# A change to a kernel

A Trainium2 kernel in raw Bass for eight cores. Each change is traced through the code before it is run; then its result is given, and at the end why.

## The inputs

From the reference program:

~~~python
kernel_name = 'mk_seq_postln_d1_jaxref_r8_698a29'
_drawn_inputs = setup_inputs
def setup_inputs(seed: int=0):
    np.random.seed(seed)
    _w = jnp.asarray
    def _L0_attn_setup():
        import jax, jax.numpy as jnp
        import numpy as np
        B, L = (4, 256)
        D_MODEL, D_INNER, D_STATE, DT_RANK, D_CONV = (128, 256, 16, 64, 4)
        key = jax.random.key(seed)
        ks = jax.random.split(key, 10)
        s = lambda k, shape, sc: jax.random.normal(k, shape, dtype=jnp.float32) * sc
        return {'x': s(ks[0], (B, L, D_MODEL), 1.0), 'W_in': s(ks[1], (2 * D_INNER, D_MODEL), D_MODEL ** (-0.5)), 'conv_w': s(ks[2], (D_INNER, D_CONV), D_CONV ** (-0.5)), 'conv_b': s(ks[3], (D_INNER,), 0.02), 'A_log': jnp.log(jnp.arange(1, D_STATE + 1, dtype=jnp.float32)), 'D': jnp.ones((D_INNER,), dtype=jnp.float32), 'W_x': s(ks[4], (DT_RANK + 2 * D_STATE, D_INNER), D_INNER ** (-0.5)), 'W_dt': s(ks[5], (D_INNER, DT_RANK), DT_RANK ** (-0.5)), 'b_dt': s(ks[6], (D_INNER,), 0.02) - 4.0, 'W_out': s(ks[7], (D_MODEL, D_INNER), D_INNER ** (-0.5))}
    _L0_attn_in = _L0_attn_setup()
    def _L0_ffn_setup():
        import jax, jax.numpy as jnp
        import numpy as np
        E = 8
        K = 2
        D = 128
        P = 512
        key = jax.random.key(seed)
        ks = jax.random.split(key, 8)
        s = lambda fan_in: 1.0 / np.sqrt(fan_in)
        x = jax.random.normal(ks[0], (2, 256, D), dtype=jnp.float32)
        W1 = jax.random.normal(ks[1], (E, D, P), dtype=jnp.float32) * s(D)
        b1 = jax.random.normal(ks[2], (E, P), dtype=jnp.float32) * 0.01
        W2 = jax.random.normal(ks[3], (E, P, D), dtype=jnp.float32) * s(P)
        b2 = jax.random.normal(ks[4], (E, D), dtype=jnp.float32) * 0.01
        Wr = jax.random.normal(ks[5], (D, E), dtype=jnp.float32) * s(D)
        br = jax.random.normal(ks[6], (E,), dtype=jnp.float32) * 0.01
        return {'x': x, 'W1': W1, 'b1': b1, 'W2': W2, 'b2': b2, 'Wr': Wr, 'br': br}
    _L0_ffn_in = _L0_ffn_setup()
    _d = {'L0_attn_x': _L0_attn_in['x'], 'L0_attn_W_in': _L0_attn_in['W_in'], 'L0_attn_conv_w': _L0_attn_in['conv_w'], 'L0_attn_conv_b': _L0_attn_in['conv_b'], 'L0_attn_A_log': _L0_attn_in['A_log'], 'L0_attn_D': _L0_attn_in['D'], 'L0_attn_W_x': _L0_attn_in['W_x'], 'L0_attn_W_dt': _L0_attn_in['W_dt'], 'L0_attn_b_dt': _L0_attn_in['b_dt'], 'L0_attn_W_out': _L0_attn_in['W_out'], 'L0_ffn_W1': _L0_ffn_in['W1'], 'L0_ffn_b1': _L0_ffn_in['b1'], 'L0_ffn_W2': _L0_ffn_in['W2'], 'L0_ffn_b2': _L0_ffn_in['b2'], 'L0_ffn_Wr': _L0_ffn_in['Wr'], 'L0_ffn_br': _L0_ffn_in['br']}
    _x0 = _d['L0_attn_x']
    _d['L0_attn_x'] = jax.random.normal(jax.random.fold_in(jax.random.key(seed), 1), (4, 1024, 128), dtype=_x0.dtype)
    del _x0
    return _d
def setup_inputs(seed=0):
    import zlib
    import numpy as np
    out = dict(_drawn_inputs(seed))
    spreads = {'L0_attn_D': (1.0, 0.2)}
    factors = {'L0_attn_b_dt': 64.0,
     'L0_ffn_b1': 8.0,
     'L0_ffn_b2': 8.0,
     'L0_attn_W_x': 8.0,
     'L0_attn_W_dt': 8.0,
     'L0_attn_A_log': 8.0}
    for name, (base, spread) in spreads.items():
        noise = np.random.default_rng([zlib.crc32(name.encode()), seed]).standard_normal(out[name].shape)
        drawn = base * np.exp(spread * noise) if base else spread * noise
        out[name] = jnp.asarray(drawn.astype(out[name].dtype))
    for name, factor in factors.items():
        out[name] = (out[name] * factor).astype(out[name].dtype)
    return out
~~~

## The kernel

This version passes the check below. Parts that the changes do not touch are left out, as marked.

~~~python
from contextlib import ExitStack
import numpy as np
import concourse.bass as bass
# ... lines 4 to 19 stand in the diff
    DI = wdt_in.shape[1]
    DH = DI // P
    RK = wdt_in.shape[0] - 1
    NS = (P - RK) // 4
    NE, PF = 2 * w1_in.shape[0], w1_in.shape[3]
    NC = PF // P
    TILES = HALF // P
    CHUNKS = 2
    TC = HALF // CHUNKS
    NT = TC // P
    TAPS = 4
    assert DM == P and DH == 2 and RK == 64 and NS == 16 and NE == 8 and NC == 4 and HALF == 512 and TILES == 4
# ... lines 32 to 38 left out
    NP = NS // 2
    PAIRS = CHUNKS * NP
    EF_RING, ABAR_RING, RING = 5, 6, 2
    Q = P // 2
    DG = DI // Q
    PAIR = DG * TC
    EXPERTS_HELD = 4
    HIDDEN = EXPERTS_HELD * NC
# ... lines 47 to 51 left out
    def sb(name, shape, dt=F32, scope=ctx):
        return scope.enter_context(nc.sbuf_tensor(name, shape, dt))
    def ps(name, shape):
        return ctx.enter_context(nc.psum_tensor(name, shape, F32))
    def sem(name):
        return ctx.enter_context(nc.semaphore(name))
    with ctx:
        mats = sb("mats", [P, 2 * DH + 2, P])
        wx, wout, ident, later_t = mats[:, 0:DH], mats[:, DH:2 * DH], mats[:, 2 * DH], mats[:, 2 * DH + 1]
        ones = sb("ones", [P, P])
        select = sb("select", [P, 2 * NS, Q], F32R)
        fold, turn_pick, d_diag = sb("fold", [P, Q]), sb("turn_pick", [P, 2]), sb("d_diag", [P, DH, P])
        w_in = sb("w_in", [P, 2 * DI])
        wdt = sb("wdt", [RK + 1, DI])
        vec = sb("vec", [P, NV])
        conv_w = vec[:, at["conv_w"]].rearrange("p (h k) -> p h k", h=DH)
        conv_b, d_skip, b1, b2, wr, br, alog, flag = (
            vec[:, at[n]] for n in ("conv_b", "d", "b1", "b2", "wr", "br", "alog", "flag"))
        a_exp, a_neg = sb("a_exp", [P, NS + NP]), sb("a_neg", [P, NS + NP])
        wr_hi, wr_lo = sb("wr_hi", [P, NE], F32R), sb("wr_lo", [P, NE], F32R)
# ... lines 72 to 75 left out
        x_sb = sb("x_sb", [P, TOKENS])
        xs_m = sb("xs_m", [P, DH, HALF])
        gate = sb("gate", [P, DH, HALF])
        bc_parts = sb("bc_parts", [P, HALF], F32R)
        b_warm = sb("b_warm", [P, TILES, NS, 2])
        u_w = sb("u_w", [P, TILES, DI])
        dt_both, u_both = sb("dt_both", [P, DG, HALF]), sb("u_both", [P, DG, HALF])
        h = [sb(f"h{i}", [P, DG, TC]) for i in range(RING)]
        hc = [sb(f"hc{i}", [P, DG, TC]) for i in range(RING)]
# ... lines 85 to 101 left out
        w2 = sb("w2", [P, NE, NC, DM], scope=before_ctx)
        hidden = sb("hidden", [P, HIDDEN, TC], scope=before_ctx)
        ef_room = [sb(f"ef{i}", [P, PAIR], scope=before_ctx) for i in range(EF_RING)]
        abar = sb("abar", [P, ABAR_RING, PAIR], scope=before_ctx)
        before_ctx.close()
        w2_lo = sb("w2_lo", [P, NE, NC, DM], F32R)
        hidden_lo_ring = sb("hidden_lo", [P, HIDDEN, TC], F32R)
        w2_hi_room = [sb(f"w2_hi{i}", [P, PAIR], F32R) for i in range(EF_RING)]
# ... lines 110 to 127 stand in the diff
        dt_late = h[0][:].rearrange("p g t -> p (g t)")[:, 0:DI]
        warmup = ef_room[0][:]
        w2_hi = [w[:, 0:2 * PF].rearrange("p (e c d) -> p e c d", e=2, c=NC) for w in w2_hi_room[0:NE // 2]]
        hidden_hi = hidden_hi_room[:, 0:EXPERTS_HELD, 0:NC * TC].rearrange("p e (c t) -> p e c t", c=NC)
        hidden_of, hidden_lo = (ring[:].rearrange("p (e c) t -> p e c t", c=NC) for ring in (hidden, hidden_lo_ring))
# ... lines 133 to 142 stand in the diff
        ysum_bank = banks[6]
        wide = banks[4:6]
        y_of = [(banks[7], banks[1])[e % 2] for e in range(NE)] + [(banks[7], banks[1], banks[2], banks[3])[e % 4] for e in range(NE)]
        attn_bank = [(banks[7], banks[0])[c][:, 0:TC] for c in range(CHUNKS)]
        x1t_bank = [(banks[1], banks[2])[c][:, 0:TC] for c in range(CHUNKS)]
        score_bank = [(banks[7], banks[3])[c][:, 0:NT * NE] for c in range(CHUNKS)]
        route_bank = [(banks[1], banks[3])[c][0:NE, 0:TC] for c in range(CHUNKS)]
        sum_bank = [(banks[6], banks[0])[c][:, 0:TC] for c in range(CHUNKS)]
        route_dram = nc.dram_tensor("route_scratch", (CHUNKS, NE, TC), F32, kind="Internal").ap()
        w_xr_loaded, w_z_loaded = sem("w_xr_loaded"), sem("w_z_loaded")
# ... lines 153 to 160 stand in the diff
        xr_ready, conv_begun, conv_step, tail_step = sem("xr_ready"), sem("conv_begun"), sem("conv_step"), sem("tail_step")
        xs_ready, z_ready, gate_ready = sem("xs_ready"), sem("z_ready"), sem("gate_ready")
# ... lines 163 to 174 stand in the diff
        h0_copied, b_warm_cleared = sem("h0_copied"), sem("b_warm_cleared")
        ef_read = sem("ef_read")
        gated, attn_ready = sem("gated"), sem("attn_ready")
        ln1_step, ln1_pow, ln1_done = sem("ln1_step"), sem("ln1_pow"), sem("ln1_done")
        ln2_step, ln2_pow, ln2_done = sem("ln2_step"), sem("ln2_pow"), sem("ln2_done")
        x1t_ready, x1t_hi_done, x1t_lo_done = sem("x1t_ready"), sem("x1t_hi_done"), sem("x1t_lo_done")
        score_ready, router_step, router_exp, route_turned, route_copied = (
            sem("score_ready"), sem("router_step"), sem("router_exp"), sem("route_turned"), sem("route_copied"))
        route_stored = sem("route_stored")
        weight_loaded = [sem(f"weight_loaded{i}") for i in range(4)]
        w1_hi_done, w1_split = sem("w1_hi_done"), sem("w1_split")
        w2_hi_done, w2_split = sem("w2_hi_done"), sem("w2_split")
# ... lines 187 to 198 left out
        def hidden_room_free(engine, e, j):
            if e >= EXPERTS_HELD:
                engine.wait_ge(y_ready, NE + e - EXPERTS_HELD + 1)
            elif (e, j) == (0, 0):
# ... lines 203 to 206 left out
            else:
                engine.wait_ge(hidden_hi_dve, HI_ON_DVE.index((e, j)) + 1)
        def tokens(c):
# ... lines 210 to 217 stand in the diff
        @block.sync
        def _(sp):
            sp.dma_start(w_in[:, 0:DI], w_in_in[0]).then_inc(w_xr_loaded, 16)
            sp.dma_start(x_sb[:, 0:HALF], xt[0]).then_inc(xw_loaded, 16)
            sp.dma_start(x_sb[:, HALF:TOKENS], xt[1]).then_inc(xm_loaded, 16)
            sp.dma_start(mats[:], mats_in).then_inc(mats_loaded, 16)
            sp.dma_start(w_in[:, DI:2 * DI], w_in_in[1]).then_inc(w_z_loaded, 16)
# ... lines 225 to 254 stand in the diff
                sp.dma_start(route_dram[c], route_rows[:]).then_inc(route_stored, 16)
                sp.wait_ge(route_stored, 16 * (c + 1))
                for k in range(4):
                    if c > 0:
                        sp.wait_ge(y_taken, NE * (c - 1) + 2 * k + 2)
                    sp.dma_start(weight[:, 2 * k:2 * k + 2, :],
                                 route_dram[c, 2 * k:2 * k + 2].partition_broadcast(P)).then_inc(weight_loaded[k], 16)
                if c > 0:
                    sp.wait_ge(ln2_done, c)
                    sp.dma_start(out[(c - 1) * TC:c * TC].rearrange("(t p) c -> p t c", p=P),
                                 x1[:, tiles(c - 1), :]).then_inc(out_stored, 16)
            sp.wait_ge(ln2_done, CHUNKS)
# ... lines 267 to 270 left out
        def _(pool):
# ... lines 272 to 276 left out
            pool.memset(b_warm[:], 0.0).then_inc(b_warm_cleared, 1)
            def over_partitions(rows):
                return rows.unsqueeze(2).to_broadcast([P, 2 * NS, Q])
            pool.wait_ge(mats_loaded, 16)
            pool.tensor_tensor(select[:], over_partitions(ident[:, RK:RK + 2 * NS]), over_partitions(ident[:, RK + 2 * NS:P]),
                               ALU.add).then_inc(select_set, 1)
            def rest_of_w1(k):
                two = slice(2 * k, 2 * k + 2)
# ... lines 285 to 307 stand in the diff
                pool.tensor_tensor(r[:], v[:], minus_half[:], ALU.pow).then_inc(done, 1)
            def route_exp(c):
                pool.wait_ge(router_step, ROUTER_STEPS * c + 3)
                pool.tensor_tensor(e_below[:], euler[:], below[:], ALU.pow).then_inc(router_exp, 1)
            def add_expert(c, e):
# ... lines 313 to 315 left out
                pool.tensor_tensor(total[c % 2][:], total[c % 2][:], weighted[e % 2][:], ALU.add).then_inc(ffn_added, 1)
# ... lines 317 to 351 left out
        def _(act):
            act.dma_start(vec[:], vec_in).then_inc(vec_loaded, 16)
            act.preload_act_table(ACT.Silu)
            def conv_begin(k):
# ... lines 356 to 358 left out
                act.activation(dst[:, i, :], xr_bank[k], ACT.Identity, bias=conv_b[:, i:i + 1],
                               scale=conv_w[:, i, TAPS - 1:TAPS]).then_inc(conv_begun, 1)
            def silu_x(k):
                dst = xs_w if k < DH else xs_m[:]
                act.wait_ge(conv_step, (TAPS - 1) * (k + 1))
                act.activation(dst[:, k % DH, :], dst[:, k % DH, :], ACT.Silu).then_inc(xs_ready, 1)
            def round_w1(k):
                act.wait_ge(w1_loaded[k], 16)
                act.copy(w1_hi[:, 2 * k:2 * k + 2], w1_raw[:, 2 * k:2 * k + 2]).then_inc(w1_hi_done, 1)
# ... lines 368 to 433 stand in the diff
                elif n >= ABAR_RING:
                    act.wait_ge(scan_done, n - ABAR_RING + 1)
                act.activation(abar_of[n], dt_both[:, :, tokens(c)], ACT.Exp,
                               scale=a_neg[:, NS + k:NS + k + 1]).then_inc(abar_ready, 1)
            def copy_h0_rows(k):
                act.wait_ge(ef_read, 2 * k + 2)
                if k > 1:
                    act.wait_ge(h0_turned, k - 1)
                act.copy(h0_rows[k % 2][:], h0_rows_bank[k % 2]).then_inc(h0_copied, 1)
            def carry_out(k):
                act.wait_ge(scan_done, k + 1)
                act.copy(carry[1][:, k, :], h[k % RING][:, :, TC - 1]).then_inc(carried, 1)
            def carry_in(k):
# ... lines 447 to 475 stand in the diff
                    round_w1({4: 1, 6: 2, 7: 3}[k])
            for n in range(NP + 1, PAIRS - 2):
                decay(n)
                if n == NP + 1:
                    carry_out(NP - 1)
            decay(PAIRS - 2)
            decay(PAIRS - 1)
            def x1_hi(c):
# ... lines 484 to 486 left out
                act.copy(x1t_hi[:], x1t_bank[c]).then_inc(x1t_hi_done, 1)
# ... lines 488 to 497 left out
            def gelus(c):
                for pair in range(NE * NC // 2):
# ... lines 500 to 503 left out
                    G, E = NE * NC // 2 * c + pair, NE * c + 2 * pair // NC
# ... lines 505 to 509 left out
                    for j in range(2):
                        ins = act.activation(hidden[:, (2 * G + j) % HIDDEN, :], wide[G % 2][:, j * TC:(j + 1) * TC],
# ... lines 512 to 524 left out
        def _(dve):
# ... lines 526 to 529 left out
            def conv_tails():
                for back in range(1, TAPS):
                    for k in range(DH, 2 * DH):
# ... lines 533 to 535 left out
                        dve.scalar_tensor_tensor(out=xs_m[:, i, 0:back], in0=xr_bank[i][:, HALF - back:HALF], scalar=tap,
                                                 in1=xs_m[:, i, 0:back], op0=ALU.mult, op1=ALU.add).then_inc(tail_step, 1)
            def conv_taps(k):
                dst = xs_w if k < DH else xs_m[:]
                i = k % DH
                done = (TAPS - 1) * k
                dve.wait_ge(conv_begun, k + 1)
                if k >= DH:
                    dve.wait_ge(tail_step, (TAPS - 1) * DH)
                for back in range(1, TAPS):
                    tap = conv_w[:, i, TAPS - 1 - back:TAPS - back]
                    if back > 1:
                        dve.wait_ge(conv_step, done)
                    ins = dve.scalar_tensor_tensor(out=dst[:, i, back:HALF], in0=xr_bank[k][:, 0:HALF - back], scalar=tap,
# ... lines 550 to 622 stand in the diff
                c, k = divmod(n, NP)
                dve.wait_ge(drive_done, n + 1)
                dve.wait_ge(abar_ready, n + 1)
                dve.wait_ge(*((carry_ready, k + 1) if c == 0 else (carried, k + 1)))
                if n >= RING:
                    dve.wait_ge(hc_done, n - RING + 1)
                    dve.wait_ge(carried, min(n - RING + 1, NP))
                for g in range(DG):
                    ins = dve.tensor_tensor_scan(h[n % RING][:, g], abar_of[n][:, g], drive[:, g],
                                                 carry[c][:, k, g:g + 1], ALU.mult, ALU.add)
                ins.then_inc(scan_done, 1)
            def times_c(n):
# ... lines 635 to 639 left out
                dve.tensor_tensor(hc[n % RING][:], h[n % RING][:], over_groups(c_rows), ALU.mult).then_inc(hc_done, 1)
# ... lines 641 to 656 left out
            def normalise(c, bank, powered, mv, r, done):
                dve.wait_ge(powered, c + 1)
                for i in range(NT):
                    ins = dve.tensor_scalar(x1[:, c * NT + i, :], bank[:, i * P:(i + 1) * P], mv[:, i, 0:1], r[:, i:i + 1],
# ... lines 661 to 710 left out
            def weigh(c, e):
                E = NE * c + e
# ... lines 713 to 720 left out
            def split_hidden(e):
# ... lines 722 to 726 left out
                for j in range(2):
                    if (e, j) in LO_ON_DVE:
                        hidden_rounded(dve, e, j)
                        dve.tensor_tensor(half_of(hidden_lo, e, j), half_of(hidden_of, e, j), half_of(hidden_hi, e, j).bitcast(F32),
                                          ALU.subtract).then_inc(hidden_lo_dve, 1)
# ... lines 732 to 737 left out
                dve.wait_ge(attn_ready, c + 1)
                statistics(c, attn_bank[c], stats, meanvar, vareps, ln1_step)
            def norm1_end(c):
# ... lines 741 to 746 stand in the diff
            gate_y(0)
            scan(8)
            norm1_begin(0)
# ... lines 750 to 800 left out
        def _(pe):
# ... lines 802 to 806 left out
            for k in range(2 * DH):
                i, side = k % DH, k // DH
                if k == DH:
                    pe.wait_ge(xm_loaded, 16)
                pe.matmul(xr_bank[k], w_in[:, i * P:(i + 1) * P], x_sb[:, side * HALF:(side + 1) * HALF], start=True,
                          stop=True).then_inc(xr_ready, 1)
            def gate_in(i):
                pe.matmul(z_bank[i], w_in[:, DI + i * P:DI + (i + 1) * P], x_sb[:, HALF:TOKENS], start=True,
                          stop=True).then_inc(z_ready, 1)
            def project_warm(i):
                pe.wait_ge(xs_ready, i + 1)
                return pe.matmul(xdbl_bank[0:RK, :], wx[:, i, 0:RK], xs_w[:, i, :], start=(i == 0), stop=(i == DH - 1))
# ... lines 819 to 836 stand in the diff
            for t in reversed(range(TILES)):
                ins = pe.matmul(vw_bank[:, t, :], dt_rank_w[:, t * P:(t + 1) * P], wdt[:], start=True, stop=True)
# ... lines 839 to 869 stand in the diff
                for i in range(DH):
                    pe.matmul(ysum_bank[:, i * TC:(i + 1) * TC], d_diag[:, i, :], xs_m[:, i, tokens(c)], start=(i == 0),
                              stop=False)
            def sum_pair(n):
                pe.wait_ge(hc_done, n + 1)
                for g in range(DG):
                    i, q = divmod(g, 2)
                    ins = pe.matmul(ysum_bank[q * Q:(q + 1) * Q, i * TC:(i + 1) * TC], fold[:], hc[n % RING][:, g, :],
                                    start=False, stop=(n % NP == NP - 1 and i == DH - 1))
                ins.then_inc(hc_summed, 1)
            def spread(bank, row, n, ready):
                c = n // NP
                pe.matmul(bank, select[RK:P, row:row + 2].rearrange("p r q -> p (r q)"),
# ... lines 883 to 891 stand in the diff
            def rows_of_c(n):
                pe.wait_ge(drive_done, n + 1)
                if n > 0:
                    pe.wait_ge(hc_done, n)
                spread(c_rows, NS + 2 * (n % NP), n, c_ready)
# ... lines 897 to 900 left out
            def start_state(s):
                k, j = divmod(s, 2)
                if j == 0 and k >= 2:
                    pe.wait_ge(carry_ready, k - 1)
                if s == 0:
                    pe.wait_ge(warm_copied, 2)
# ... lines 907 to 913 stand in the diff
            def turn_states(k):
                if k == 0:
                    pe.wait_ge(picks_set, 2)
                pe.wait_ge(h0_copied, k + 1)
                for g in range(DG):
                    for j in range(2):
                        ins = pe.matmul(h0_turn_bank[k % 2][j * Q:(j + 1) * Q, g:g + 1], h0_rows[k % 2][:, g * Q:(g + 1) * Q],
                                        turn_pick[:, j:j + 1], start=True, stop=True)
                ins.then_inc(h0_turned, 1)
# ... lines 923 to 930 left out
            def out_projection(c):
                pe.wait_ge(gated, c + 1)
                for t in range(NT):
                    for i in range(DH):
                        ins = pe.matmul(attn_bank[c][:, t * P:(t + 1) * P], gated_y[:, i, t * P:(t + 1) * P], wout[:, i, :],
                                        start=False, stop=(t == NT - 1 and i == DH - 1))
                ins.then_inc(attn_ready, 1)
            def x1_turn(c):
                pe.wait_ge(ln1_done, c + 1)
                for t in range(NT):
                    ins = pe.transpose(x1t_bank[c][:, t * P:(t + 1) * P], x1[:, c * NT + t, :], ident)
# ... lines 942 to 948 left out
            def scores(c):
                pe.wait_ge(x1t_lo_done, c + 1)
                if c == 0:
                    pe.wait_ge(wr_split, 2)
                for t in range(NT):
                    w = slice(t * P, (t + 1) * P)
                    ins = split_product(score_bank[c][:, t * NE:(t + 1) * NE], x1t_hi[:, w], x1t_lo[:, w], wr_hi[:], wr_lo[:])
                ins.then_inc(score_ready, 1)
            def first_layer(c, e):
                for k in range(0, NC, 2):
                    G = (NE * NC * c + NC * e + k) // 2
                    if c == 0 and e % 2 == 0 and k == 0:
                        pe.wait_ge(w1_split, e // 2 + 1)
# ... lines 962 to 968 stand in the diff
                        w = slice((k + j) * P, (k + j + 1) * P)
                        ins = split_product(wide[G % 2][:, j * TC:(j + 1) * TC], w1_hi[:, e, w], w1_lo[:, e, w], x1t_hi[:],
                                            x1t_lo[:], rhs_lo_ready=(x1t_lo_done, c + 1) if e + k + j == 0 else None)
                    ins.then_inc(w1_ready, 1)
            def second_layer(c, e):
                E = NE * c + e
# ... lines 975 to 986 left out
                if c > 0:
                    pe.wait_ge(w2_split, e // 2 + 1)
                    for k in range(NC):
                        if k % 2 == 0:
                            half = e, k // 2
# ... lines 992 to 995 left out
                        i, hi, lo = e % (EXPERTS_HELD), w2_hi[e // 2][:, e % 2, k, :], w2_lo[:, e, k, :]
                        ins = split_product(y_of[E][:, 0:TC], hi, lo, hidden_hi[:, i, k], hidden_lo[:, i, k], k == 0, k == NC - 1)
                    ins.then_inc(y_ready, 1)
                    return
                for k in range(NC):
                    if k % 2 == 0:
                        pe.wait_ge(gelu_done, (NC * E + k) // 2 + 1)
                    ins = pe.matmul(y_of[E][:, 0:TC], w2[:, e, k, :], hidden[:, (NC * E + k) % HIDDEN, :], start=(k == 0),
                                    stop=(k == NC - 1))
                ins.then_inc(y_ready, 1)
            def route_turn(c):
                pe.wait_ge(router_step, ROUTER_STEPS * (c + 1))
                for t in range(NT):
                    ins = pe.transpose(route_bank[c][:, t * P:(t + 1) * P], route[:, t, :], ident)
# ... lines 1010 to 1102 left out
    half = length // 2
# ... lines 1104 to 1120 left out
        np.eye(P, dtype=np.float32)[:, None], np.tri(P, k=-1, dtype=np.float32)[:, None]], axis=1)
    in_parts = lambda w, n: w.reshape(w.shape[0], n, -1).transpose(1, 0, 2)
    w1 = np.asarray(inputs["L0_ffn_W1"])
    w2 = np.asarray(inputs["L0_ffn_W2"])
# ... lines 1125 to 1133 left out
    for core in range(CORES):
# ... lines 1135 to 1151 left out
~~~

## The check

Each version is built for the chip and then run in the instruction-level simulator with its race detector on. The run must end, and the outputs must be finite and agree with the reference within bounds. A version can fail by a data race, a semaphore race, a deadlock, NaN or inf, wrong values, a read of memory that it has not written, or a refusal by the build. The simulator fills memory that was never written with NaN and refuses most reads of bytes that still belong to an earlier tile. The race detector takes semaphore waits and drains, with what follows from them, as order. Queue order serves between TensorE's matmuls and transposes, except in the row-tile case below; on another engine it does not order a compute instruction's write after an earlier compute instruction's read, whatever the distance. It also counts as data races, when nothing orders them, two engines on one PSUM bank and 32-partition quadrant, reads included; two matmuls from different row tiles of one tiling mode into one bank and quadrant; and two Pool instructions in which different Q7 cores both read or both write the same 16 partitions, the cores being counted from each operand's start partition. A wait on an engine's compute instruction covers its earlier compute instructions. Most reads of SBUF or PSUM bytes last written under another tensor's name are refused, padding included.

## Change 1, to the kernel above

~~~diff
--- before.py
+++ after.py
@@ -4,16 +4,12 @@
 from concourse import mybir
 F32 = mybir.dt.float32
 F32R = mybir.dt.float32r
-U8 = mybir.dt.uint8
 ALU = mybir.AluOpType
 ACT = mybir.ActivationFunctionType
 AX_X = mybir.AxisListType.X
 CORES = 8
 P = 128
 EPS = 1e-5
-LOG1P_SMALL = 2.0 ** -8
-EXP_CAP = 40.0
-EXP_LN = "natural_log_exp_and_others"
 def mamba_moe_half(nc, xt, w_in_in, mats_in, wdt_in, vec_in, w1_in, w2_in, out):
     DM, HALF = xt.shape[1:]
     TOKENS = 2 * HALF
@@ -110,18 +106,13 @@
         hidden_hi_room = sb("hidden_hi", [P, ABAR_RING, PAIR], F32R)
         ef = [e[:].rearrange("p (c d) -> p c d", c=TILES) for e in ef_room]
         w1_raw = hidden[:].rearrange("p a b -> p (a b)").rearrange("p (e f) -> p e f", e=NE)
-        w2_flat = w2[:].rearrange("p e c d -> p (e c d)")
         weight_flat = weight[:].rearrange("p e t -> p (e t)")
         WIDE = DH * HALF
         xs_w = weight_flat[:, 0:WIDE].rearrange("p (h t) -> p h t", h=DH)
         dt_w = weight_flat[:, WIDE:2 * WIDE].rearrange("p (c d) -> p c d", c=TILES)
-        dt_m, u_m = (w2_flat[:, i * WIDE:(i + 1) * WIDE].rearrange("p (h t) -> p h t", h=DH) for i in range(2))
-        abar_flat = abar[:].rearrange("p n r -> p (n r)")
-        e_w, l_w, p_w, e_m, l_m, p_m = (abar_flat[:, i * WIDE:(i + 1) * WIDE] for i in range(6))
         h_flat, hc_flat = (ring[1][:].rearrange("p g t -> p (g t)") for ring in (h, hc))
-        small_w, small_m = (h_flat[:, i * WIDE // 4:(i + 1) * WIDE // 4].bitcast(U8) for i in range(2))
+        dt_m = h_flat.rearrange("p (i t) -> p i t", i=DH)
         dt_rank_w, dt_rank_m = (hc_flat[0:RK + 1, i * HALF:(i + 1) * HALF] for i in range(2))
-        bc_low = hc[0][RK + 2 * NS:P].rearrange("p g t -> p (g t)")[:, 0:HALF]
         def by_group(flat):
             return flat.rearrange("p (g t) -> p g t", g=DG)
         abar_of = [by_group(abar[:, n % ABAR_RING]) for n in range(PAIRS - 1)] + [by_group(ef_room[-1][:])]
@@ -133,10 +124,10 @@
         A, B, C = ps("A", [P, 1024]), ps("B", [P, 1024]), ps("C", [P, 1024])
         bank6, bank7 = ps("bank6", [P, 512]), ps("bank7", [P, 512])
         banks = [A[:, 0:512], A[:, 512:1024], B[:, 0:512], B[:, 512:1024], C[:, 0:512], C[:, 512:1024], bank6[:], bank7[:]]
-        xr_bank, z_bank, xdbl_bank = banks[0:4], (banks[7], banks[4]), banks[6]
+        xr_bank, z_bank, xdbl_bank = banks[0:4], (banks[5], banks[4]), banks[6]
         bw_bank = banks[7][:, 0:TILES * NS].rearrange("p (c s) -> p c s", c=TILES)
-        vw_bank, vm_bank = A[:].rearrange("p (c d) -> p c d", c=TILES), banks[2:4]
-        xst_bank = later_bank = C[:].rearrange("p (c d) -> p c d", c=TILES)
+        xst_bank, vm_bank = A[:].rearrange("p (c d) -> p c d", c=TILES), [b.rearrange("p (i t) -> p i t", i=DH) for b in banks[2:4]]
+        vw_bank = later_bank = C[:].rearrange("p (c d) -> p c d", c=TILES)
         b_rows, c_rows, drive = banks[0][:, 0:TC], banks[0][:, TC:2 * TC], by_group(B[:])
         h0_turn_bank = [banks[i][:, DI:DI + DG] for i in (7, 1)]
         h0_rows_bank = [banks[i][:, 0:DI] for i in (7, 1)]
@@ -153,8 +144,8 @@
         xw_loaded, xm_loaded, vec_loaded = sem("xw_loaded"), sem("xm_loaded"), sem("vec_loaded")
         mats_loaded, wdt_loaded, w1_loaded = sem("mats_loaded"), sem("wdt_loaded"), [sem(f"w1_loaded{i}") for i in range(4)]
         w2_loaded = sem("w2_loaded")
-        dt_crossed, u_crossed, dt_own, u_own = sem("dt_crossed"), [sem(f"u_crossed{c}") for c in range(CHUNKS)], sem("dt_own"), sem("u_own")
-        dt_own_moved, u_own_moved = sem("dt_own_moved"), sem("u_own_moved")
+        dt_crossed, u_crossed = ([sem(f"{n}_crossed{c}") for c in range(CHUNKS)] for n in ("dt", "u"))
+        dt_own, u_own, dt_own_moved = sem("dt_own"), [sem(f"u_own{c}") for c in range(CHUNKS)], sem("dt_own_moved")
         warmup_set, dve_set, pool_set, wr_split, select_set, picks_set, d_diag_ready, h0_cleared = (
             sem("warmup_set"), sem("dve_set"), sem("pool_set"), sem("wr_split"), sem("select_set"), sem("picks_set"),
             sem("d_diag_ready"), sem("h0_cleared"))
@@ -163,12 +154,10 @@
         xdbl_w_ready, b_warm_ready, warm_copied = sem("xdbl_w_ready"), sem("b_warm_ready"), sem("warm_copied")
         xdbl_m_ready, main_copied, bc_ready = sem("xdbl_m_ready"), sem("main_copied"), sem("bc_ready")
         v_w_ready, v_m_ready, xst_ready = sem("v_w_ready"), sem("v_m_ready"), sem("xst_ready")
-        abs_done, exp_done, ln_done, soft_step = (
-            [sem(f"{n}_{side}") for side in ("w", "m")] for n in ("abs_done", "exp_done", "ln_done", "soft_step"))
-        xst_copied, late_summed = sem("xst_copied"), sem("late_summed")
-        dt_w_ready, dt_m_ready, u_w_ready, u_m_ready = sem("dt_w_ready"), sem("dt_m_ready"), sem("u_w_ready"), sem("u_m_ready")
+        late_summed, bc_rounded = sem("late_summed"), sem("bc_rounded")
+        dt_w_ready, dt_m_ready, u_w_ready = sem("dt_w_ready"), sem("dt_m_ready"), sem("u_w_ready")
         a_exp_ready, a_ready, later_ready = sem("a_exp_ready"), sem("a_ready"), sem("later_ready")
-        e_ready, f_pool, h0_turned = sem("e_ready"), sem("f_pool"), sem("h0_turned")
+        e_ready, f_dve, f_pool, h0_turned = sem("e_ready"), sem("f_dve"), sem("f_pool"), sem("h0_turned")
         carry_ready, carried = sem("carry_ready"), sem("carried")
         abar_ready, b_ready, c_ready = sem("abar_ready"), sem("b_ready"), sem("c_ready")
         drive_done, scan_done, hc_done, hc_summed = sem("drive_done"), sem("scan_done"), sem("hc_done"), sem("hc_summed")
@@ -210,8 +199,10 @@
             return slice(c * TC, (c + 1) * TC)
         def tiles(c):
             return slice(c * NT, (c + 1) * NT)
-        def columns(i):
-            return slice(i * WIDE // 2, (i + 1) * WIDE // 2)
+        LATE, EARLY = slice(TILES // 2, TILES), slice(0, TILES // 2)
+        BY_DVE = 2
+        def half_of_channels(j):
+            return slice(j * Q, (j + 1) * Q)
         def over_groups(rows):
             return rows.unsqueeze(1).to_broadcast([P, DG, TC])
         block = ctx.enter_context(nc.Block())
@@ -225,30 +216,23 @@
             sp.dma_start(wdt[:], wdt_in).then_inc(wdt_loaded, 16)
             for k in range(4):
                 sp.dma_start(w1_raw[:, 2 * k:2 * k + 2], w1_in[k]).then_inc(w1_loaded[k], 16)
-            def half_of_channels(j):
-                return slice(j * Q, (j + 1) * Q)
-            for k in range(DH):
-                i = DH - 1 - k
-                sp.wait_ge(dt_m_ready, k + 1)
+            def cross_dt(c):
+                sp.wait_ge(dt_m_ready, c + 1)
                 for j in range(2):
-                    sp.dma_start(dt_both[half_of_channels(j), 2 * i + 1 - j, :], dt_m[half_of_channels(1 - j), i, :]).then_inc(dt_crossed, 16)
-            for c in range(CHUNKS):
-                sp.wait_ge(u_m_ready, c + 1)
+                    sp.dma_start(dt_both[half_of_channels(1 - j), j::2, tokens(c)],
+                                 dt_m[half_of_channels(j), :, tokens(c)]).then_inc(dt_crossed[c], 16)
+            def cross_u(c):
                 for j in range(2):
-                    sp.dma_start(u_both[half_of_channels(j), 1 - j::2, tokens(c)],
-                                 u_m[half_of_channels(1 - j), :, tokens(c)]).then_inc(u_crossed[c], 16)
+                    sp.wait_ge(u_own[c], j + 1)
+                    sp.dma_start(u_both[half_of_channels(1 - j), j::2, tokens(c)],
+                                 u_both[half_of_channels(j), j::2, tokens(c)]).then_inc(u_crossed[c], 16)
+            cross_dt(0)
+            cross_u(0)
+            cross_dt(1)
             for j in range(2):
                 sp.dma_start(dt_both[half_of_channels(j), j::2, tokens(1)],
                              dt_m[half_of_channels(j), :, tokens(1)]).then_inc(dt_own_moved, 16)
-                sp.dma_start(u_both[half_of_channels(j), j::2, tokens(1)],
-                             u_m[half_of_channels(j), :, tokens(1)]).then_inc(u_own_moved, 16)
-            sp.wait_ge(dt_crossed, 16 * 2 * DH)
-            sp.wait_ge(dt_own, 2)
-            sp.wait_ge(u_own, 2)
-            for c in range(CHUNKS):
-                sp.wait_ge(u_crossed[c], 16 * 2)
-            sp.wait_ge(dt_own_moved, 16 * 2)
-            sp.wait_ge(u_own_moved, 16 * 2)
+            cross_u(1)
             sp.dma_start(w2[:], w2_in).then_inc(w2_loaded, 16)
             for c in range(CHUNKS):
                 sp.wait_ge(route_copied, c + 1)
@@ -285,23 +269,9 @@
                 pool.wait_ge(w1_hi_done, k + 1)
                 pool.tensor_tensor(w1_lo[:, two], w1_raw[:, two], w1_hi[:, two].bitcast(F32), ALU.subtract).then_inc(w1_split, 1)
             rest_of_w1(0)
-            pool.wait_ge(dt_w_ready, 1)
-            pool.tensor_tensor(dt_late, dt_w[:, TILES - 2], dt_w[:, TILES - 1], ALU.add).then_inc(late_summed, 1)
-            late, early = slice(TILES // 2, TILES), slice(0, TILES // 2)
-            for k, half in enumerate((late, early)):
-                pool.wait_ge(xst_copied, 1)
-                pool.wait_ge(dt_w_ready, k + 1)
-                pool.tensor_tensor(u_w[:, half], dt_w[:, half], u_w[:, half], ALU.mult).then_inc(u_w_ready, 1)
-            lo = bc_parts[RK + 2 * NS:P, :]
-            pool.wait_ge(main_copied, 3)
             pool.wait_ge(u_w_ready, 2)
-            pool.tensor_tensor(lo, bc_low, lo.bitcast(F32), ALU.subtract).then_inc(bc_ready, 1)
-            pool.wait_ge(bc_ready, 1)
-            for k, half in enumerate((late, early)):
-                pool.wait_ge(e_ready, k + 1)
-                pool.tensor_tensor(ef[0][:, half], ef[0][:, half], u_w[:, half], ALU.mult).then_inc(f_pool, 1)
-            for s in range(1, NS):
-                pool.wait_ge(e_ready, s + 2)
+            for s in range(BY_DVE, NS):
+                pool.wait_ge(e_ready, s + BY_DVE + 1)
                 pool.tensor_tensor(ef[s % EF_RING][:], ef[s % EF_RING][:], u_w[:], ALU.mult).then_inc(f_pool, 1)
             def power(step, value, done, v, r):
                 pool.wait_ge(step, value)
@@ -368,66 +338,46 @@
             def gate_z(i):
                 act.wait_ge(z_ready, i + 1)
                 act.activation(gate[:, i, :], z_bank[i], ACT.Silu).then_inc(gate_ready, 1)
-            def soft_exp_w(k):
-                w = columns(1 - k)
-                act.wait_ge(abs_done[0], k + 1)
-                act.activation(e_w[:, w], e_w[:, w], ACT.Softplus).then_inc(exp_done[0], 1)
-            def soft_ln_w(k):
-                w = columns(1 - k)
-                act.wait_ge(exp_done[0], k + 1)
-                act.activation(l_w[:, w], e_w[:, w], ACT.Ln, bias=1.0).then_inc(ln_done[0], 1)
+            def d_row(i):
+                act.wait_ge(mats_loaded, 16)
+                act.activation(d_diag[:, i, :], ident, ACT.Copy, scale=d_skip[:, i:i + 1]).then_inc(d_diag_ready, 1)
             act.wait_ge(vec_loaded, 16)
+            act.copy(wr_hi[:], wr).then_inc(wr_split, 1)
             conv_begin(0)
             conv_begin(1)
             conv_begin(2)
+            d_row(0)
             silu_x(0)
             conv_begin(3)
             gate_z(0)
+            d_row(1)
             silu_x(1)
             gate_z(1)
             act.wait_ge(xdbl_w_ready, 1)
             act.copy(dt_rank_w[0:RK, :], xdbl_bank[0:RK, :]).then_inc(warm_copied, 1)
             round_w1(0)
-            act.wait_ge(xst_ready, 1)
-            act.copy(u_w[:], xst_bank).then_inc(xst_copied, 1)
             silu_x(2)
-            act.copy(wr_hi[:], wr).then_inc(wr_split, 1)
             silu_x(3)
             act.preload_act_table(ACT.Softplus)
-            soft_exp_w(0)
-            soft_exp_w(1)
             act.wait_ge(xdbl_m_ready, 1)
             act.copy(dt_rank_m[0:RK, :], xdbl_bank[0:RK, :]).then_inc(main_copied, 1)
-            soft_ln_w(0)
-            soft_ln_w(1)
+            for k, half in enumerate((LATE, EARLY)):
+                act.wait_ge(v_w_ready, k + 1)
+                act.activation(dt_w[:, half], vw_bank[:, half], ACT.Softplus).then_inc(dt_w_ready, 1)
+            for c in range(CHUNKS):
+                act.wait_ge(v_m_ready, c + 1)
+                act.activation(dt_m[:, :, tokens(c)], vm_bank[c], ACT.Softplus).then_inc(dt_m_ready, 1)
+            act.preload_act_table(ACT.Exp)
             act.activation(a_exp[:], alog, ACT.Exp).then_inc(a_exp_ready, 1)
-            act.wait_ge(b_warm_ready, 1)
-            act.wait_ge(b_warm_cleared, 1)
-            for j in range(2):
-                ins = act.copy(b_warm[:, :, j::2, j], bw_bank[:, :, j::2])
-            ins.then_inc(warm_copied, 1)
-            for k in range(2):
-                act.wait_ge(v_m_ready, k + 1)
-                act.activation(e_m[:, columns(1 - k)], vm_bank[1 - k], ACT.Abs).then_inc(abs_done[1], 1)
-            for k in range(2):
-                w = columns(1 - k)
-                act.wait_ge(abs_done[1], k + 1)
-                act.wait_ge(dt_w_ready, k + 1)
-                act.activation(A[:, w], e_m[:, w], ACT.Exp, scale=-1.0).then_inc(exp_done[1], 1)
-                act.wait_ge(exp_done[1], k + 1)
-                act.activation(l_m[:, w], A[:, w], ACT.Ln, bias=1.0).then_inc(ln_done[1], 1)
-            act.copy(bc_parts[RK:P, :], xdbl_bank[RK:P, :]).then_inc(main_copied, 1)
-            act.copy(bc_low, xdbl_bank[RK + 2 * NS:P, :]).then_inc(main_copied, 1)
-            act.wait_ge(mats_loaded, 16)
-            for i in range(DH):
-                act.activation(d_diag[:, i, :], ident, ACT.Copy, scale=d_skip[:, i:i + 1]).then_inc(d_diag_ready, 1)
+            act.wait_ge(a_exp_ready, 1)
+            act.activation(a_neg[:], a_exp[:], ACT.Copy, scale=-1.0).then_inc(a_ready, 1)
             def decay_to_end(s):
                 if s >= EF_RING:
                     act.wait_ge(ef_read, s - EF_RING + 1)
                 act.activation(ef[s % EF_RING][:], later_bank, ACT.Exp, scale=a_neg[:, s:s + 1]).then_inc(e_ready, 1)
             def decay(n):
                 c, k = divmod(n, NP)
-                act.wait_ge(dt_crossed, 16 * 2 * DH)
+                act.wait_ge(dt_crossed[c], 16 * 2)
                 act.wait_ge(*((dt_own, 2) if c == 0 else (dt_own_moved, 16 * 2)))
                 if n == PAIRS - 1:
                     act.wait_ge(ef_read, NS)
@@ -447,29 +397,26 @@
                 act.wait_ge(h0_turned, k + 1)
                 act.activation(carry[0][:, k, :], h0_turn_bank[k % 2], ACT.Copy, scale=flag[:, 0:1]).then_inc(carry_ready, 1)
             act.wait_ge(a_ready, 1)
-            for k, half in enumerate((slice(TILES // 2, TILES), slice(0, TILES // 2))):
-                act.wait_ge(later_ready, k + 1)
-                act.activation(ef[0][:, half], later_bank[:, half], ACT.Exp, scale=a_neg[:, 0:1]).then_inc(e_ready, 1)
-            def copy_own(whole, both, ready, value, done):
-                act.wait_ge(ready, value)
-                for j in range(2):
-                    p = slice(j * Q, (j + 1) * Q)
-                    act.copy(both[p, j::2, tokens(0)], whole[p, :, tokens(0)]).then_inc(done, 1)
+            for s in range(BY_DVE):
+                for k, half in enumerate((LATE, EARLY)):
+                    act.wait_ge(later_ready, k + 1)
+                    act.activation(ef[s][:, half], later_bank[:, half], ACT.Exp, scale=a_neg[:, s:s + 1]).then_inc(e_ready, 1)
             AHEAD = 4
-            decay_to_end(1)
             decay_to_end(2)
-            copy_own(dt_m, dt_both, dt_m_ready, 2, dt_own)
-            copy_own(u_m, u_both, u_m_ready, 1, u_own)
-            decay_to_end(3)
-            decay(0)
             for k in range(NP):
                 copy_h0_rows(k)
-                if 2 * k + AHEAD < NS:
+                if k == 0:
+                    decay(0)
+                elif 2 * k + AHEAD < NS:
                     decay_to_end(2 * k + AHEAD)
                 carry_in(k)
+                if k == 0:
+                    decay_to_end(3)
                 decay(k + 1)
                 if k > 0:
                     carry_out(k - 1)
+                if k == 0:
+                    decay_to_end(AHEAD)
                 if 2 * k + AHEAD + 1 < NS:
                     decay_to_end(2 * k + AHEAD + 1)
                 if k in (4, 6, 7):
@@ -550,73 +497,60 @@
                                                    in1=dst[:, i, back:HALF], op0=ALU.mult, op1=ALU.add)
                     ins.then_inc(conv_step, 1)
                     done += 1
-            def soft_begin_w(k):
-                w = columns(1 - k)
-                dve.wait_ge(v_w_ready, k + 1)
-                dve.tensor_scalar(e_w[:, w], A[:, w], EXP_CAP, None, ALU.min).then_inc(abs_done[0], 1)
+            dve.wait_ge(wr_split, 1)
+            dve.tensor_tensor(wr_lo[:], wr, wr_hi[:].bitcast(F32), ALU.subtract).then_inc(wr_split, 1)
             conv_taps(0)
             conv_taps(1)
             conv_tails()
             conv_taps(2)
             conv_taps(3)
-            soft_begin_w(0)
             dve.wait_ge(mats_loaded, 16)
             dve.tensor_tensor(fold[:], ident[:, 0:Q], ident[:, Q:P], ALU.add).then_inc(picks_set, 1)
             dve.tensor_reduce(turn_pick[:], ident.rearrange("p (t r) -> p r t", t=TILES)[:, 0:2, :], AX_X, ALU.add).then_inc(picks_set, 1)
-            soft_begin_w(1)
-            dve.wait_ge(wr_split, 1)
-            dve.tensor_tensor(wr_lo[:], wr, wr_hi[:].bitcast(F32), ALU.subtract).then_inc(wr_split, 1)
-            def softplus(side, bank, e, log, poly, curve, small, dt, done):
-                def begin(k):
-                    w = columns(1 - k)
-                    dve.wait_ge(exp_done[side], k + 1)
-                    if side:
-                        dve.wait_ge(ln_done[side], k + 1)
-                    dve.tensor_scalar(poly[:, w], e[:, w], -0.5, 1.0, ALU.mult, ALU.add).then_inc(soft_step[side], 1)
-                    dve.tensor_scalar(small[:, w], e[:, w], LOG1P_SMALL, None, ALU.is_lt).then_inc(soft_step[side], 1)
-                def square(k, stepped):
-                    w = columns(1 - k)
-                    dve.wait_ge(soft_step[side], stepped)
-                    dve.tensor_tensor(curve[:, w], poly[:, w], e[:, w], ALU.mult).then_inc(soft_step[side], 1)
-                def mend(k, stepped):
-                    w = columns(1 - k)
-                    dve.wait_ge(soft_step[side], stepped)
-                    dve.wait_ge(ln_done[side], k + 1)
-                    dve.copy_predicated(log[:, w], small[:, w], curve[:, w]).then_inc(soft_step[side], 1)
-                def add(k, stepped):
-                    w = columns(1 - k)
-                    dve.wait_ge(soft_step[side], stepped)
-                    if side == 0:
-                        dve.tensor_tensor(dt[:, w], bank[:, w], log[:, w], ALU.max).then_inc(done, 1)
-                    else:
-                        dve.scalar_tensor_tensor(out=dt[:, w], in0=bank[:, w], scalar=0.0, in1=log[:, w], op0=ALU.max,
-                                                 op1=ALU.add).then_inc(done, 1)
-                begin(0)
-                square(0, 2)
-                begin(1)
-                mend(0, 3)
-                square(1, 5)
-                add(0, 6)
-                mend(1, 7)
-                add(1, 8)
-            dt_w_flat, dt_m_flat = weight_flat[:, WIDE:2 * WIDE], w2_flat[:, 0:WIDE]
-            softplus(0, A[:], e_w, l_w, p_w, p_w, small_w, dt_w_flat, dt_w_ready)
+            dve.wait_ge(b_warm_ready, 1)
+            dve.wait_ge(b_warm_cleared, 1)
+            for j in range(2):
+                ins = dve.tensor_copy(b_warm[:, :, j::2, j], bw_bank[:, :, j::2])
+            ins.then_inc(warm_copied, 1)
             dve.wait_ge(warm_copied, 2)
             dve.memset(h0_rows_bank[0], 0.0).then_inc(h0_cleared, 1)
-            dve.wait_ge(a_exp_ready, 1)
-            dve.tensor_scalar(a_neg[:], a_exp[:], -1.0, None, ALU.mult).then_inc(a_ready, 1)
-            softplus(1, B[:], A[:], l_m, p_m, A[:], small_m, dt_m_flat, dt_m_ready)
-            dve.wait_ge(dt_m_ready, 2)
-            dve.wait_ge(xs_ready, 2 * DH)
+            lo = slice(RK + 2 * NS, P)
+            dve.wait_ge(xdbl_m_ready, 1)
+            dve.tensor_copy(bc_parts[RK:P, :], xdbl_bank[RK:P, :]).then_inc(bc_rounded, 1)
+            dve.wait_ge(bc_rounded, 1)
+            dve.tensor_tensor(bc_parts[lo, :], xdbl_bank[lo, :], bc_parts[lo, :].bitcast(F32), ALU.subtract).then_inc(bc_ready, 1)
+            def u_of_warm(k, half):
+                dve.wait_ge(dt_w_ready, k + 1)
+                dve.tensor_tensor(u_w[:, half], xst_bank[:, half], dt_w[:, half], ALU.mult).then_inc(u_w_ready, 1)
+            def u_of_main(c):
+                dve.wait_ge(dt_m_ready, c + 1)
+                dve.wait_ge(xs_ready, 2 * DH)
+                for j in range(2):
+                    p = half_of_channels(j)
+                    dve.tensor_tensor(u_both[p, j::2, tokens(c)], dt_m[p, :, tokens(c)], xs_m[p, :, tokens(c)],
+                                      ALU.mult).then_inc(u_own[c], 1)
+            dve.wait_ge(dt_w_ready, 1)
+            dve.tensor_tensor(dt_late, dt_w[:, TILES - 2], dt_w[:, TILES - 1], ALU.add).then_inc(late_summed, 1)
+            dve.wait_ge(xst_ready, 1)
+            u_of_warm(0, LATE)
+            dve.wait_ge(u_w_ready, 1)
             dve.memset(h0_rows_bank[1], 0.0).then_inc(h0_cleared, 1)
-            for c in range(CHUNKS):
-                dve.tensor_tensor(u_m[:, :, tokens(c)], dt_m[:, :, tokens(c)], xs_m[:, :, tokens(c)], ALU.mult).then_inc(u_m_ready, 1)
+            u_of_main(0)
+            u_of_warm(1, EARLY)
+            for j in range(2):
+                p = half_of_channels(j)
+                dve.tensor_copy(dt_both[p, j::2, tokens(0)], dt_m[p, :, tokens(0)]).then_inc(dt_own, 1)
+            for s in range(BY_DVE):
+                for k, half in enumerate((LATE, EARLY)):
+                    dve.wait_ge(e_ready, 2 * s + k + 1)
+                    dve.wait_ge(u_w_ready, k + 1)
+                    dve.tensor_tensor(ef[s][:, half], ef[s][:, half], u_w[:, half], ALU.mult).then_inc(f_dve, 1)
             def drive_in(n):
                 c = n // NP
                 if n > 0:
                     dve.wait_ge(scan_done, n)
                 dve.wait_ge(u_crossed[c], 16 * 2)
-                dve.wait_ge(*((u_own, 2) if c == 0 else (u_own_moved, 16 * 2)))
+                dve.wait_ge(u_own[c], 2)
                 dve.wait_ge(b_ready, n + 1)
                 dve.tensor_tensor(drive, u_both[:, :, tokens(c)], over_groups(b_rows), ALU.mult).then_inc(drive_done, 1)
             def scan(n):
@@ -741,6 +675,8 @@
                 normalise(c, attn_bank[c], ln1_pow, meanvar, rstd, ln1_done)
             for n in range(NP):
                 drive_in(n)
+                if n == 0:
+                    u_of_main(1)
                 scan(n)
                 times_c(n)
             drive_in(8)
@@ -819,18 +755,24 @@
             def project_main(i):
                 pe.wait_ge(xs_ready, DH + i + 1)
                 return pe.matmul(xdbl_bank, wx[:, i, :], xs_m[:, i, :], start=(i == 0), stop=(i == DH - 1))
+            def b_of_warm(i):
+                for t in range(TILES):
+                    ins = pe.matmul(bw_bank[:, t, :], xs_w[:, i, t * P:(t + 1) * P], wx[:, i, RK:RK + NS],
+                                    start=(i == 0 and t == 0), stop=(i == DH - 1 and t == TILES - 1))
+                return ins
             pe.wait_ge(w_z_loaded, 16)
             gate_in(0)
+            gate_in(1)
             pe.wait_ge(mats_loaded, 16)
             project_warm(0)
-            gate_in(1)
+            b_of_warm(0)
             project_warm(1).then_inc(xdbl_w_ready, 1)
-            pe.wait_ge(gate_ready, DH)
+            pe.wait_ge(tail_step, (TAPS - 1) * DH)
             for t in range(TILES):
                 for i in range(DH):
                     ins = pe.transpose(xst_bank[:, t, i * P:(i + 1) * P], xs_w[:, i, t * P:(t + 1) * P], ident)
             ins.then_inc(xst_ready, 1)
-            pe.wait_ge(tail_step, (TAPS - 1) * DH)
+            pe.wait_ge(gate_ready, DH)
             pe.wait_ge(warm_copied, 1)
             pe.wait_ge(dve_set, 1)
             pe.wait_ge(wdt_loaded, 16)
@@ -839,31 +781,27 @@
                 if t % 2 == 0:
                     ins.then_inc(v_w_ready, 1)
             project_main(0)
-            pe.matmul(banks[7], ident, x_sb[:, 0:512], start=True, stop=True)
+            b_of_warm(1).then_inc(b_warm_ready, 1)
             project_main(1).then_inc(xdbl_m_ready, 1)
-            for t in range(TILES):
-                for i in range(DH):
-                    ins = pe.matmul(bw_bank[:, t, :], xs_w[:, i, t * P:(t + 1) * P], wx[:, i, RK:RK + NS], start=(i == 0),
-                                    stop=(i == DH - 1))
-            ins.then_inc(b_warm_ready, 1)
             pe.wait_ge(main_copied, 1)
             pe.wait_ge(conv_step, (TAPS - 1) * 2 * DH)
-            for i in reversed(range(DH)):
-                pe.matmul(vm_bank[i], wdt[:, i * P:(i + 1) * P], dt_rank_m[:], start=True, stop=True).then_inc(v_m_ready, 1)
-            pe.wait_ge(xst_copied, 1)
+            for c in range(CHUNKS):
+                for i in range(DH):
+                    ins = pe.matmul(vm_bank[c][:, i, :], wdt[:, i * P:(i + 1) * P], dt_rank_m[:, tokens(c)], start=True, stop=True)
+                ins.then_inc(v_m_ready, 1)
             pe.wait_ge(dt_w_ready, 1)
             pe.matmul(later_bank[:, 3, :], later_t, dt_w[:, 3, :], start=True, stop=True)
             pe.matmul(later_bank[:, 2, :], ones[:], dt_w[:, 3, :], start=True, stop=False)
             pe.matmul(later_bank[:, 2, :], later_t, dt_w[:, 2, :], start=False, stop=True).then_inc(later_ready, 1)
             pe.wait_ge(late_summed, 1)
+            pe.wait_ge(dt_w_ready, 2)
             pe.matmul(later_bank[:, 0:2, :], ones[:], dt_late.unsqueeze(1).to_broadcast([P, 2, DI]), start=True, stop=False)
-            pe.wait_ge(dt_w_ready, 2)
             pe.matmul(later_bank[:, 1, :], later_t, dt_w[:, 1, :], start=False, stop=False)
             pe.matmul(later_bank[:, 0, :], ones[:], dt_w[:, 1, :], start=False, stop=False)
             pe.matmul(later_bank[:, 0, :], later_t, dt_w[:, 0, :], start=False, stop=True).then_inc(later_ready, 1)
             def skip_in(c):
                 if c == 0:
-                    pe.wait_ge(main_copied, 3)
+                    pe.wait_ge(bc_ready, 1)
                     pe.wait_ge(d_diag_ready, DH)
                 else:
                     pe.wait_ge(gated, c)
@@ -883,9 +821,8 @@
                           bc_parts[RK:P, tokens(c)], start=True, stop=True).then_inc(ready, 1)
             def rows_of_b(n):
                 if n == 0:
-                    pe.wait_ge(bc_ready, 1)
                     pe.wait_ge(select_set, 1)
-                    pe.wait_ge(dt_m_ready, 2)
+                    pe.wait_ge(u_w_ready, 2)
                 else:
                     pe.wait_ge(drive_done, n)
                 spread(b_rows, 2 * (n % NP), n, b_ready)
@@ -907,7 +844,7 @@
                 if j == 0 and k < 2:
                     pe.wait_ge(h0_cleared, k + 1)
                 for t in reversed(range(TILES)):
-                    pe.wait_ge(f_pool, s + 2 if s > 0 else TILES // 2 - t // 2)
+                    pe.wait_ge(*((f_dve, 2 * s + TILES // 2 - t // 2) if s < BY_DVE else (f_pool, s - BY_DVE + 1)))
                     ins = pe.matmul(h0_rows_bank[k % 2][32 * t:32 * t + 2], b_warm[:, t, s, :],
                                     ef[s % EF_RING][:, t, :], start=(j == 0), stop=(j == 1))
                 ins.then_inc(ef_read, 1)
@@ -962,7 +899,7 @@
                     if e + k == 0:
                         pe.wait_ge(x1t_hi_done, c + 1)
                     if G == 0:
-                        pe.wait_ge(e_ready, NS + 1)
+                        pe.wait_ge(e_ready, NS + BY_DVE)
                     if G >= 2:
                         pe.wait_ge(gelu_done, G - 1)
                     for j in range(2):
~~~

### Trace

1. Hunks in order.
   - Constants `U8`, `LOG1P_SMALL`, `EXP_CAP`, `EXP_LN` go.
   - `dt_m` moves from `w2` to `h_flat`, that is `h[1]`. `u_m`, `bc_low`, `small_*` and the softplus scratch in `abar` go.
   - PSUM: `z_bank` is banks 5 and 4, `xst_bank` is A (banks 0, 1), `vw_bank` shares C with `later_bank`, `vm_bank` is banks 2 and 3 split by token chunk.
   - Semaphores: `dt_crossed` becomes two, `u_own` two; `f_dve` and `bc_rounded` are new; `u_own_moved` and the softplus steps go.
   - SP: `cross_dt` and `cross_u` per chunk; the six waits before the `w2` load go.
   - Pool: products only for s from 2.
   - ACT: direct Softplus from PSUM, new order of decays.
   - DVE: `b_warm`, `bc_parts`, `u_w`, `u_both`, `dt_both` and the first two `ef` products.
   - PE: reordered projections, `b_of_warm`, new waits.

2. Banks 0 and 1 under `xst_bank`. Earlier they are `xr_bank[0:2]`, read by ACT `conv_begin` and by DVE taps and tails. PE waits `pe.wait_ge(tail_step, (TAPS - 1) * DH)` = 6; the sixth tail follows `conv_taps(0)` and `(1)`, which waited on `conv_begun`. Closed.

3. Are bank 1's later users ordered? `u_of_warm(0, LATE)` reads tiles 2 and 3 (bank 1). `dve.wait_ge(u_w_ready, 1)` precedes `dve.memset(h0_rows_bank[1], 0.0)`. Bank 0 holds tiles 0 and 1; `rows_of_b(0)` waits `u_w_ready` 2. Both are ordered.

4. Bank C: gates read banks 5 and 4, and PE waits `gate_ready` 2 before the `vw_bank` matmuls. Tiles 3, 2 (bank 5) go first, then 1, 0. `later_bank` tiles 3, 2 overwrite bank 5 after `dt_w_ready` 1, while ACT reads bank 4. The moved `pe.wait_ge(dt_w_ready, 2)` now precedes the first write into bank 4. Closed.

5. Bank 7 in `b_of_warm`: `start` is set only for i = 0, t = 0. The other tiles of i = 0 find their bits clear and overwrite; i = 1 adds. The Trainium skill's PSUM page gives this as one of the two working idioms. The intervening matmuls write banks 6, 0, 1, 4, 5, never 7.

6. Bank 6: ACT reads partitions 0 to 63, DVE 64 to 127, different quadrants. `bc_parts` is rounded, `bc_rounded` waited, then rows 96 to 127 get the remainder from one PSUM and one SBUF input. `skip_in(0)` waits `bc_ready` 1 and PE earlier waited `main_copied` 1. Closed.

7. `warm_copied` has two sources: ACT (dt_rank_w) and DVE (b_warm). Could the DVE one meet PE's wait for 1? DVE waits `b_warm_ready`, which PE raises only after that wait. No.

8. Counts of `e_ready`: s = 0 gives 1, 2; s = 1 gives 3, 4; s = 2 gives 5 = `s + BY_DVE + 1`; s = 15 gives 18 = `NS + BY_DVE`. `f_dve`: s = 1, t = 3 needs 2 + 2 - 1 = 3, t = 0 needs 4; four increments exist. `f_pool` for s = 15 needs 14, and Pool makes 14. ACT order: 2, then k = 0: 3, 4, 5; k = 1: 6, 7; the last pair 14, 15 comes at k = 5. `copy_h0_rows(0)` needs `ef_read` 2, from s = 0, 1 only. No cycle appears.

9. Banks 2 and 3: ACT reads both in Softplus; DVE `drive_in(0)` overwrites both before `u_of_main(1)` waits for `dt_m_ready` 2. Is the read of bank 3 ordered? DVE has by then waited `e_ready` 1 to 4, raised by ACT after both Softplus calls. It is ordered.

10. Now `dt_m` in `h[1]`. Its layout is `"p (i t) -> p i t"` with i = 2, t = 512. Tokens(1) are columns 256 to 511 and 768 to 1023, which are groups 1 and 3 of `h[1]`. Readers: DVE `u_of_main(0)`, the `dt_own` copies, `u_of_main(1)`; SP's `cross_dt(0)`, `cross_dt(1)` and the two `dt_own_moved` DMAs. The first new writer is `scan(1)`, since `h[n % RING]` with n = 1 is `h[1]`, all four groups.

11. DVE's own reads: `u_of_main(1)` is issued after `drive_in(0)` and before `scan(0)`. `drive_in(1)` waits `scan_done` 1, which covers it. `cross_dt(0)` is covered by `act.wait_ge(dt_crossed[c], 16 * 2)` in `decay(0)`, then `abar_ready`.

12. What orders `cross_dt(1)` and the `dt_own_moved` DMAs before `scan(1)`? The scan waits `drive_done` 2, `abar_ready` 2, `carry_ready` 2; the `n >= RING` branch is not taken.
    - `drive_done` 2 comes from `drive_in(1)`, which waits `scan_done` 1, `u_crossed[0]` 32, `u_own[0]` 2, `b_ready` 2.
    - `abar_ready` 2 comes from `decay(1)`: c = 0, so `dt_crossed[0]` and `dt_own`.
    - `carry_ready` 2 goes through `h0_turned`, `h0_copied`, `ef_read`, `f_dve`, `f_pool`, `e_ready`, with no DMA of chunk 1.
    - `dt_crossed[1]` and `dt_own_moved` are waited for in `decay(8)` and after, which follows `scan(1)` by far.

13. Does `u_crossed[0]` help? SP runs `cross_dt(0)`, `cross_u(0)`, `cross_dt(1)`, so those DMAs precede the ones in question. Their count does not show the later DMAs done. The former block of SP waits before the `w2` load is gone, and no scan waited on that load in printed lines.

14. Left-out lines: part of `times_c` and some PE lines. They are unchanged, and the old `dt_crossed` was one semaphore, not a list, so they cannot name `dt_crossed[1]`. The printed scan, drive and decay contain no such wait. The DMA reads of `h[1]` groups 1 and 3 and the write of `scan(1)` are therefore unordered.

15. `u_both` chunk 1: `cross_u(1)` waits `u_own[1]` per half, and `drive_in(8)` waits both semaphores. `dt_late` in `h[0]`: its PE readers precede `later_ready` 2, hence `e_ready`, hence `scan(0)`. `w2` no longer carries `dt_m`, so its load is free of those waits. Softplus inputs centre near -256 by the scaled `b_dt`, so overflow is not suggested.

16. Forecast: the one fault found is the write of `h[1]` by `scan(1)` against the chunk 1 DMA reads of `dt_m`. In time the DMAs will probably be done, so values would be right, but nothing orders the pair and the race detector should report it. Nothing else met earlier fails.

Verdict before the run: it fails with a data race (chance of passing: 8 in 100).

### Result

The version failed with a data race.

~~~text
RaceCondition: Single-core race (core 0)
WRITE(h1) without proper synchronization with prior op READ(h1) that updates dt_crossed1 to 16, but this WRITE only waited on dt_crossed1 >= 0. The prior op is SDMA packets on HWDGE queue of SP (qSPDynamicHW) engines 0,1,2,3,4,5,6,7,8,9,10,11,12,13,14,15 (#14 on engine 0).
Prior Instruction I-70 :  SP DMACopy wait:S[dt_m_ready]>=2 out=[dt.float32@dt_both_set+131328:[[2048, 64], [1024, 2], [1, 256]]] in=[dt.float32@h1_set+256:[[1024, 64], [512, 2], [1, 256]]] queue=qSPDynamicHW mode=Copy oob_is_err=True cce_op=AluOpType.bypass single_packet=False ant_dge_precooked=False  update:S[dt_crossed1]+=16
Current Instruction I-684 : DVE TensorScalarPtr out=[dt.float32@h1_set+256:[[1024, 128], [1, 256]]] in=[dt.float32@abar_set+1280:[[6144, 128], [1, 256]], dt.float32@carry0_set+5:[[32, 128], [1, 1]], dt.float32@B_set+256:[[1024, 128], [1, 256]]] op0=AluOpType.mult reverse0=False op1=AluOpType.add reverse1=False apply_transpose=False is_tensor_scalar_addr=False is_scalar_tensor_tensor=True is_tensor_tensor_scan=True negate_second_output=False 
~~~

## Trying a fix

Step 12 found this fault: I-684 is group 1 of scan(1), writing h1 columns 256 to 511, while I-70 is a chunk 1 DMA of cross_dt(1) reading them. dt_crossed1 stands at 0 in DVE's knowledge; dt_own_moved is equally missing.

~~~diff
--- before.py
+++ after.py
@@ -559,4 +559,7 @@
                 dve.wait_ge(abar_ready, n + 1)
                 dve.wait_ge(*((carry_ready, k + 1) if c == 0 else (carried, k + 1)))
+                if n == 1:
+                    dve.wait_ge(dt_crossed[1], 16 * 2)
+                    dve.wait_ge(dt_own_moved, 16 * 2)
                 if n >= RING:
                     dve.wait_ge(hc_done, n - RING + 1)
~~~

Each semaphore has exactly two DMAs of 16, so a wait for 32 covers all four chunk 1 reads of dt_m before scan(1). SP issues them after dt_m_ready 2 and u_own[0] 2, none of which needs scan(1), so no cycle arises. The full counts leave no uncounted increment. A later race or wrong value that the first report hid remains the main risk. Chance of passing: 77 in 100.

The patched version passed the check.

The pass confirms that the added order suffices and that nothing else in the check stood behind the race; the patched version was not run on a chip. The patch cures the fault. It gives up the overlap of `scan(1)` with the four DMAs, groups 0 and 2 included, which they do not read. `decay(1)` could hold the waits instead, which no run tested. No run tested the `dt_own_moved` wait alone.

## Why change 1 failed

The rule is the Trainium skill's on DMA: the completion semaphore is the order an author has, so a compute instruction that overwrites a DMA's source must be ordered behind that DMA, for instance by a wait for its full count. In the passing kernel `dt_m` lay in `w2`, and SP waited for `dt_crossed` and `dt_own_moved` before it loaded `w2`. On a chip nothing stops the scan overtaking the DMA and spoiling `dt_both`; whether it would is not run.

The trace in hindsight. The forecast was right. Step 12 decided it, by listing what each of the scan's three waits leads back to; step 10 had placed chunk 1 of `dt_m` in groups 1 and 3.

Step 14 rested partly on left-out lines, and the message settles that doubt for `dt_crossed[1]`. Step 16's remark that the DMAs will probably be done in time is a guess that no run shows. The `dt_own_moved` half of the finding rests on the printed lines and is not named by the message; the patched version waits for it as well.

To carry over. When a change moves a buffer that DMAs read onto bytes that compute later overwrites, trace from the first overwriting instruction back to a wait that covers every DMA that reads the old bytes, each chunk separately where the semaphores are split by chunk.
